# Superpixel attention block followed by a top-two mixture-of-experts feed-forward

A Trainium2 kernel in raw Bass, and a series of changes to it. Each change is traced through the code, then its result is given.

The kernel writes one instruction stream per engine and orders the streams with named semaphores. A first loop over the four images normalises `xt`, forms superpixel means in `sf`, softmaxes the pixel-to-superpixel affinities and stores them transposed in `affT`, with pooled features in `sft`. A straight section then runs the attention among superpixels, and a second image loop adds its projection to the pixels, normalises again and computes expert gates. The last loop takes 28 units of 448 pixels through four experts: the tensor engine runs both layers, ScalarE the Gelu and VectorE the low halves and the weighted sum, while SP loads and stores units. The eight banks of `ps` are reused throughout, and each reuse has to be ordered after the bank's last reader by counts on those semaphores.

## The inputs

The reference program's inputs, by name, type and shape:

~~~text
x: float32 [4, 96, 56, 56]
L0_conv_xl: float32 [1]
L0_conv_qkv_w: float32 [288, 96]
L0_conv_proj_w: float32 [96, 96]
L0_conv_proj_b: float32 [96]
L0_ffn_gate_w: float32 [96, 4]
L0_ffn_gate_b: float32 [4]
L0_ffn_w1: float32 [4, 96, 384]
L0_ffn_b1: float32 [4, 384]
L0_ffn_w2: float32 [4, 384, 96]
L0_ffn_b2: float32 [4, 96]
~~~

## The kernel

This version passes the check below.

~~~python
from contextlib import ExitStack
import numpy as np
import concourse.bass as bass
from concourse import mybir
F32 = mybir.dt.float32
F16 = mybir.dt.float16
ALU = mybir.AluOpType
ACT = mybir.ActivationFunctionType
AX = mybir.AxisListType
B, C, H, W = 4, 96, 56, 56
SP = 8
G = H // SP
GP = G + 2
N = G * G
K9 = 3 * GP
PT = 2 * W
TU = SP * W // PT
UT = TU * PT
U = B * G
T = G * TU
IMG = H * W
TOK = B * IMG
HEADS = 8
HD = C // HEADS
E = 4
HID = 4 * C
CH = HID // 128
CB = C + 1
WS = 64.0
BANK = 512
ZONE = 32
NEG = -1.0e30
def constants():
    p = np.arange(128)
    cell = (p % W) // SP + 1
    col = np.arange(GP)
    near = np.where(np.abs(col[None] - cell[:, None]) <= 1, 0.0, NEG)
    mean = (col[None] == cell[:, None]) / float(SP * SP)
    e = np.arange(E)
    below = np.tile((e[None, :] < e[:, None]).reshape(1, E * E), (128, 1))
    rank = np.tile((e - 1.5)[None], (128, 1))
    table = np.concatenate([np.eye(128), np.tile(near, (1, 3)), mean, below, rank], axis=1)
    inner = np.zeros((GP, GP))
    inner[1:-1, 1:-1] = 1.0
    row = np.tile(np.concatenate([inner.reshape(-1), np.zeros(9)]), (1, B))
    return table.astype(np.float32), row.astype(np.float32)
AW = GP * GP + 9
def build(nc, x, table, inner, wqkv, wproj, bproj, gate_w, gate_b, w1, b1, w2, b2, mid, gates, out):
    with ExitStack() as ctx:
        def sb(name, shape, dt=F32):
            return ctx.enter_context(nc.sbuf_tensor(name, shape, dt))
        def sem(name):
            return ctx.enter_context(nc.semaphore(name))
        tab = sb("tab", [128, table.shape[1]])
        o = 0
        ident = tab[:, 0:128]
        o = 128
        near = tab[:, o:o + K9]
        o += K9
        cellmean = tab[:, o:o + GP]
        o += GP
        below = tab[:, o:o + E * E]
        o += E * E
        rankmax = tab[:, o:o + E]
        ident16 = sb("ident16", [128, 128], F16)
        wqkv_sb = sb("wqkv_sb", [C, 3 * C])
        wproj_sb = sb("wproj_sb", [CB, C])
        gate_hi = sb("gate_hi", [CB, E], F16)
        gate_lo = sb("gate_lo", [CB, E], F16)
        w1_hi = sb("w1_hi", [CB, E * HID], F16)
        w1_lo = sb("w1_lo", [CB, E * HID], F16)
        w2_hi = sb("w2_hi", [128, E * CH, C], F16)
        w2_lo = sb("w2_lo", [128, E * CH, C], F16)
        b2_sb = sb("b2_sb", [C, E])
        gate_st = sb("gate_st", [CB, E])
        xc = sb("xc", [C, 2, IMG])
        xt = sb("xt", [PT, 2, T, CB])
        st = sb("st", [PT, T, 6])
        mom = sb("mom", [PT, 5, T])
        rstd = sb("rstd", [PT, T])
        minus_half = sb("minus_half", [PT, 1])
        sf = sb("sf", [C, GP * GP])
        aff = sb("aff", [PT, T, K9])
        affs = sb("affs", [PT, 2, T])
        aff16 = sb("aff16", [PT, T, 3 * ZONE], F16)
        affT = sb("affT", [3 * ZONE, TOK], F16)
        sft = sb("sft", [CB, B * N])
        zeros = sb("zeros", [PT, CB])
        sftT = sb("sftT", [N, B, C])
        srec = sb("srec", [N, B])
        sfn = sb("sfn", [C, B, N])
        q = sb("q", [HD, HEADS, B * N])
        k = sb("k", [HD, HEADS, B * N])
        vT = sb("vT", [N, B, C])
        xh = sb("xh", [CB, TOK], F16)
        xl = sb("xl", [CB, TOK], F16)
        ao = sb("ao", [N, B, C])
        aoT = sb("aoT", [CB, B, AW])
        so = sb("so", [3 * ZONE, U, C], F16)
        asm = sb("asm", [N, 3, B * HEADS])
        gl = sb("gl", [PT, T, E])
        gs = sb("gs", [PT, 4, T])
        gc = sb("gc", [PT, T, E * E])
        ga = sb("ga", [PT, 2, T, E])
        gT = sb("gT", [T * E, PT])
        big = sb("big", [128, 8 * CH * UT], F16)
        w1_st = big[0:CB, 0:2 * E * HID].bitcast(F32)
        w2_st = big[:, 2 * E * HID:2 * E * HID + 2 * E * CH * C].bitcast(F32)
        prob = big[0:N, 0:2 * B * HEADS * N].bitcast(F32).rearrange("p (b h n) -> p b h n", b=B, h=HEADS)
        probT = big[0:N, 2 * B * HEADS * N:4 * B * HEADS * N].bitcast(F32).rearrange(
            "p (b h n) -> p b h n", b=B, h=HEADS)
        HW_ = CH * UT
        h32 = [big[:, 2 * i * HW_:2 * (i + 1) * HW_].bitcast(F32).rearrange("p (c n) -> p c n", c=CH)
               for i in range(2)]
        hh = [big[:, (4 + i) * HW_:(5 + i) * HW_].rearrange("p (c n) -> p c n", c=CH) for i in range(2)]
        hl = [big[:, (6 + i) * HW_:(7 + i) * HW_].rearrange("p (c n) -> p c n", c=CH) for i in range(2)]
        spare = xc[:, :, :].rearrange("p a n -> p (a n)")
        assert E * UT * 2 + UT * 6 <= 2 * IMG
        gb = [spare[:, i * E * UT:(i + 1) * E * UT].rearrange("p (e n) -> p e n", e=E) for i in range(2)]
        o = 2 * E * UT
        tb = [spare[:, o + i * UT:o + (i + 1) * UT] for i in range(2)]
        res = [spare[:, o + (2 + i) * UT:o + (3 + i) * UT] for i in range(2)]
        acc = [spare[:, o + (4 + i) * UT:o + (5 + i) * UT] for i in range(2)]
        ps = ctx.enter_context(nc.psum_tensor("ps", [128, 8, BANK], F32))
        names = """consts_in x_in0 x_in1 init_done pool_init weights_ready split_step
            xT_done xT_copied moments_ready rstd_ready xn_ready sf_done sf_ready xnC_done xnC_ready
            logits_done shifted exp_ready aff_ready aff_hi aff_lo sft_done sft_ready affT_done affT_ready
            attn_pe attn_dve attn_act attn_step norm1_step norm3_step
            pix_done mid_ready mid_stored tT_done tT_copied x2_ready x2C_done xh_ready xl_ready
            gate_done gate_shifted gate_exp gate_ready gT_done gT_copied gates_out
            z_done hh_ready h_ready hl_ready y_done y_free unit_in0 unit_in1 part_ready sum_ready res_ready
            out_stored0 out_stored1""".split()
        S = {n: sem(n) for n in names}
        N_CONST = 11
        block = ctx.enter_context(nc.Block())
        def images(eng):
            with eng.Fori(0, B // 2) as pair:
                for par in range(2):
                    yield pair * 2 + par, par
        def unit_cols(u):
            return bass.ds(u * UT, UT)
        def rowcols(b, r):
            return bass.ds(b * IMG + r * UT, UT)
        def store_mid(sp, b):
            sp.wait_ge(S["mid_ready"], G * (b + 1))
            sp.dma_start(mid[:, b * IMG:(b + 1) * IMG], xc[:, b % 2, :]).then_inc(S["mid_stored"], 16)
        @block.sync
        def _(sp):
            def load_image(b):
                sp.dma_start(xc[:, b % 2, :], x[:, b * IMG:(b + 1) * IMG]).then_inc(S[f"x_in{b % 2}"], 16)
            load_image(0)
            for dst, src in ((tab[:], table), (wqkv_sb[:], wqkv), (wproj_sb[0:C, :], wproj),
                             (wproj_sb[C:CB, :], bproj), (gate_st[0:C, :], gate_w), (gate_st[C:CB, :], gate_b),
                             (w1_st[0:C, :], w1), (w1_st[C:CB, :], b1), (w2_st, w2), (b2_sb[:], b2)):
                sp.dma_start(dst, src).then_inc(S["consts_in"], 16)
            load_image(1)
            sp.wait_ge(S["init_done"], 1)
            sp.dma_start(aoT[C:CB, :, :], inner.rearrange("o (b n) -> o b n", b=B)).then_inc(S["consts_in"], 16)
            for b in range(2, B):
                sp.wait_ge(S["logits_done"], b - 1)
                load_image(b)
            for b in range(B):
                if b < 2:
                    sp.wait_ge(S["logits_done"], b + 3)
                else:
                    sp.wait_ge(S["tT_done"], G * (b - 1))
                    sp.wait_ge(S["mid_stored"], 16 * (b - 1))
                load_image(b)
                if b >= 1:
                    store_mid(sp, b - 1)
            store_mid(sp, B - 1)
            sp.wait_ge(S["mid_stored"], 16 * B)
            sp.wait_ge(S["gates_out"], 16 * B)
            sp.wait_ge(S["tT_done"], G * B)
            def load_unit(u, par):
                sp.dma_start(tb[par], mid[:, unit_cols(u)]).then_inc(S[f"unit_in{par}"], 16)
                sp.dma_start(gb[par], gates[:, unit_cols(u)].unsqueeze(0).to_broadcast([C, E, UT])
                             ).then_inc(S[f"unit_in{par}"], 16)
            def store_unit(u, par):
                sp.wait_ge(S["res_ready"], u + 1)
                sp.dma_start(out[:, unit_cols(u)], res[par]).then_inc(S[f"out_stored{par}"], 16)
            load_unit(0, 0)
            load_unit(1, 1)
            with sp.Fori(0, U // 2 - 1) as pair:
                for par in range(2):
                    store_unit(pair * 2 + par, par)
                    load_unit(pair * 2 + par + 2, par)
            for par in range(2):
                store_unit(U - 2 + par, par)
            for par in range(2):
                sp.wait_ge(S[f"out_stored{par}"], 16 * (U // 2))
        @block.gpsimd
        def _(pool):
            for n, (what, value) in enumerate(((xt[:, :, :, C:CB], 1.0), (minus_half[:], -0.5),
                                               (xh[C:CB, :], 1.0), (xl[C:CB, :], 0.0))):
                pool.memset(what, value).then_inc(S["pool_init"], 1)
                pool.wait_ge(S["pool_init"], n + 1)
            with pool.Fori(0, 2 * B) as n:
                pool.wait_ge(S["moments_ready"], n + 1)
                pool.tensor_tensor(rstd[:], mom[:, 4, :], minus_half[:].to_broadcast([PT, T]),
                                   ALU.pow).then_inc(S["rstd_ready"], 1)
        @block.scalar
        def _(act):
            act.wait_ge(S["init_done"], 1)
            for b, par in images(act):
                for r in range(G):
                    act.wait_ge(S["xT_done"], b * G + (r + 1))
                    act.copy(xt[:, par, r * TU:(r + 1) * TU, 0:C],
                             ps[0:PT, (G * par + r) % 2, 0:TU * C].rearrange("p (t c) -> p t c", t=TU)
                             ).then_inc(S["xT_copied"], 1)
                for r in range(G):
                    act.wait_ge(S["xnC_done"], b * G + (r + 1))
                    act.copy(xc[:, par, r * UT:(r + 1) * UT], ps[0:C, 3 + (G * par + r) % 2, 0:UT]
                             ).then_inc(S["xnC_ready"], 1)
                act.wait_ge(S["shifted"], b + 1)
                act.activation(aff[:], aff[:], ACT.Exp, scale=float(C) ** -0.5).then_inc(S["exp_ready"], 1)
                act.wait_ge(S["aff_ready"], b + 1)
                for zone in (0, 2):
                    act.copy(aff16[:, :, zone * ZONE:zone * ZONE + K9], aff[:]).then_inc(S["aff_hi"], 1)
                for r in range(G):
                    act.wait_ge(S["affT_done"], b * G + (r + 1))
                    act.copy(affT[:, rowcols(b, r)],
                             ps[0:3 * ZONE, (G * par + r) % 2, 0:UT // 2].bitcast(F16)
                             ).then_inc(S["affT_ready"], 1)
            act.wait_ge(S["attn_pe"], 3)
            act.copy(k[:].rearrange("p (a h) n -> p a (h n)", h=2), ps[0:HD, 4:8, 0:2 * B * N]
                     ).then_inc(S["attn_act"], 1)
            act.wait_ge(S["attn_dve"], 5)
            act.activation(prob, prob, ACT.Exp, scale=float(HD) ** -0.5).then_inc(S["attn_act"], 1)
            for b, par in images(act):
                for r in range(G):
                    act.wait_ge(S["tT_done"], b * G + (r + 1))
                    act.copy(xt[:, par, r * TU:(r + 1) * TU, 0:C],
                             ps[0:PT, 2 + (G * par + r) % 2, 0:TU * C].rearrange("p (t c) -> p t c", t=TU)
                             ).then_inc(S["tT_copied"], 1)
                for r in range(G):
                    act.wait_ge(S["x2C_done"], b * G + (r + 1))
                    act.copy(xh[0:C, rowcols(b, r)], ps[0:C, 4 + (G * par + r) % 2, 0:UT]
                             ).then_inc(S["xh_ready"], 1)
                act.wait_ge(S["gate_shifted"], b + 1)
                act.activation(gl[:], gl[:], ACT.Exp, scale=1.0 / WS).then_inc(S["gate_exp"], 1)
                act.wait_ge(S["gT_done"], b + 1)
                act.copy(gT[:], ps[0:T * E, 7, 0:PT]).then_inc(S["gT_copied"], 1)
                act.wait_ge(S["gT_copied"], b + 1)
                act.dma_start(gates[:, bass.ds(b * IMG, IMG)].rearrange("e (t p) -> t e p", p=PT),
                              gT[:]).then_inc(S["gates_out"], 16)
                act.wait_ge(S["gates_out"], b * 16 + 16)
            with act.Fori(0, U) as u:
                for e in range(E):
                    z = ps[:, CH * (e % 2):CH * (e % 2) + CH, 0:UT]
                    act.wait_ge(S["z_done"], u * E + (e + 1))
                    act.wait_ge(S["y_done"], u * E + e)
                    act.activation(hh[e % 2], z, ACT.Gelu, scale=1.0 / WS).then_inc(S["hh_ready"], 1)
                    act.activation(h32[e % 2], z, ACT.Gelu, scale=1.0 / WS).then_inc(S["h_ready"], 1)
        @block.vector
        def _(dve):
            class Steps:
                def __init__(self, name):
                    self.sem, self.base, self.n = S[name], 0, 0
                def image(self, b, per):
                    assert self.n in (0, per), self.n
                    self.base, self.n = b * per, 0
                def mark(self, ins):
                    ins.then_inc(self.sem, 1)
                    self.n += 1
                def settle(self):
                    dve.wait_ge(self.sem, self.base + self.n)
                def link(self, ins):
                    self.mark(ins)
                    self.settle()
            s = Steps("split_step")
            s.mark(dve.memset(sf[:], 0.0))
            s.mark(dve.memset(zeros[:], 0.0))
            s.mark(dve.memset(aff16[:], 0.0))
            s.mark(dve.memset(so[:], 0.0))
            dve.memset(asm[:, 0, :], 0.0).then_inc(S["y_done"], 1)
            for bank in range(2):
                dve.memset(asm[:, 1 + bank, :], 0.0).then_inc(S["y_free"], 1)
            s.settle()
            dve.memset(aoT[:], 0.0).then_inc(S["init_done"], 1)
            dve.wait_ge(S["consts_in"], 16 * N_CONST)
            s.mark(dve.tensor_copy(ident16[:], ident))
            for hi, lo, src in ((gate_hi[:], gate_lo[:], gate_st[:]), (w1_hi[:], w1_lo[:], w1_st),
                                (w2_hi[:].rearrange("p a c -> p (a c)"), w2_lo[:].rearrange("p a c -> p (a c)"),
                                 w2_st)):
                s.link(dve.tensor_scalar(hi, src, WS, None, ALU.mult))
                s.mark(dve.scalar_tensor_tensor(out=lo, in0=src, scalar=WS, in1=hi, op0=ALU.mult,
                                                op1=ALU.subtract))
            s.settle()
            dve.tensor_scalar(b2_sb[:], b2_sb[:], WS, None, ALU.mult).then_inc(S["weights_ready"], 1)
            dve.wait_ge(S["weights_ready"], 1)
            dve.wait_ge(S["pool_init"], 4)
            def moments(s, eps):
                me, mo, qe, qo = (st[:, :, i] for i in (1, 4, 2, 5))
                s.mark(dve.tensor_tensor(mom[:, 1, :], me, mo, ALU.subtract))
                s.mark(dve.tensor_tensor(mom[:, 0, :], me, mo, ALU.add))
                s.link(dve.tensor_tensor(mom[:, 2, :], qe, qo, ALU.add))
                s.mark(dve.scalar_tensor_tensor(out=mom[:, 3, :], in0=mom[:, 1, :], scalar=0.25,
                                                in1=mom[:, 1, :], op0=ALU.mult, op1=ALU.mult))
                s.mark(dve.tensor_scalar(mom[:, 0, :], mom[:, 0, :], 0.5, None, ALU.mult))
                s.link(dve.tensor_scalar(mom[:, 2, :], mom[:, 2, :], 1.0 / C, eps, ALU.mult, ALU.add))
                dve.tensor_tensor(mom[:, 4, :], mom[:, 3, :], mom[:, 2, :], ALU.add).then_inc(
                    S["moments_ready"], 1)
            def statistics(s, b, par, copied):
                for r in range(G):
                    dve.wait_ge(copied, b * G + (r + 1))
                    for j in range(TU):
                        ins = dve.bn_stats(st[:, r * TU + j, :], xt[:, par, r * TU + j, 0:C])
                s.link(ins)
            def normalise(par, ready):
                for r in range(G):
                    for t in range(r * TU, (r + 1) * TU):
                        ins = dve.tensor_scalar(xt[:, par, t, 0:C], xt[:, par, t, 0:C], mom[:, 0, t:t + 1],
                                                rstd[:, t:t + 1], ALU.subtract, ALU.mult)
                    ins.then_inc(ready, 1)
            s = Steps("norm1_step")
            for b, par in images(dve):
                s.image(b, 12)
                statistics(s, b, par, S["xT_copied"])
                moments(s, 1e-6)
                dve.wait_ge(S["rstd_ready"], b + 1)
                normalise(par, S["xn_ready"])
                dve.wait_ge(S["sf_done"], b + 1)
                dve.tensor_copy(sf[:, GP:GP * (G + 1)], ps[0:C, 2, 0:G * GP]).then_inc(S["sf_ready"], 1)
                dve.wait_ge(S["logits_done"], b + 1)
                cut = 4 * TU
                for bank, t0, t1 in ((5, 0, cut), (6, cut, T)):
                    s.mark(dve.tensor_tensor(
                        aff[:, t0:t1, :],
                        ps[0:PT, bank, 0:(t1 - t0) * K9].rearrange("p (t n) -> p t n", n=K9),
                        near[0:PT, :].unsqueeze(1).to_broadcast([PT, t1 - t0, K9]), ALU.add))
                s.settle()
                s.link(dve.tensor_reduce(affs[:, 0, :], aff[:], AX.X, ALU.max))
                dve.tensor_tensor(aff[:], aff[:], affs[:, 0, :].unsqueeze(2).to_broadcast([PT, T, K9]),
                                  ALU.subtract).then_inc(S["shifted"], 1)
                dve.wait_ge(S["exp_ready"], b + 1)
                s.link(dve.tensor_reduce(affs[:, 1, :], aff[:], AX.X, ALU.add))
                s.link(dve.reciprocal(affs[:, 1, :], affs[:, 1, :]))
                dve.tensor_tensor(aff[:], aff[:], affs[:, 1, :].unsqueeze(2).to_broadcast([PT, T, K9]),
                                  ALU.mult).then_inc(S["aff_ready"], 1)
                dve.wait_ge(S["aff_hi"], b * 2 + 1)
                dve.tensor_tensor(aff16[:, :, ZONE:ZONE + K9], aff[:], aff16[:, :, 0:K9],
                                  ALU.subtract).then_inc(S["aff_lo"], 1)
                dve.wait_ge(S["sft_done"], b + 1)
                dve.tensor_copy(sft[:, bass.ds(b * N, N)].rearrange("p (i j) -> p i j", j=G),
                                ps[0:CB, 7, 0:GP * GP].rearrange("p (i j) -> p i j", j=GP)[:, 1:G + 1, 1:G + 1]
                                ).then_inc(S["sft_ready"], 1)
            s.image(0, 12)
            s = Steps("attn_step")
            def grid(bank, rows, cols, n):
                return ps[0:rows, bank, 0:n * cols].rearrange("p (b c) -> p b c", b=n)
            dve.wait_ge(S["attn_pe"], 1)
            sT = grid(0, N, CB, B)
            s.link(dve.tensor_scalar(srec[:], sT[:, :, C], 1e-12, None, ALU.add))
            s.link(dve.reciprocal(srec[:], srec[:]))
            dve.tensor_tensor(sftT[:], sT[:, :, 0:C], srec[:].unsqueeze(2).to_broadcast([N, B, C]),
                              ALU.mult).then_inc(S["attn_dve"], 1)
            dve.wait_ge(S["attn_pe"], 2)
            dve.tensor_copy(sfn[:], grid(1, C, N, B)).then_inc(S["attn_dve"], 1)
            dve.wait_ge(S["attn_pe"], 3)
            dve.tensor_copy(q[:].rearrange("p (a h) n -> p a (h n)", h=2), ps[0:HD, 0:4, 0:2 * B * N]
                            ).then_inc(S["attn_dve"], 1)
            dve.wait_ge(S["attn_pe"], 4)
            dve.tensor_copy(vT[:], grid(0, N, C, B)).then_inc(S["attn_dve"], 1)
            dve.wait_ge(S["attn_pe"], 5)
            sc = ps[0:N, 4:8, 0:HEADS * N].rearrange("p b (h n) -> p b h n", h=HEADS)
            def stat(i):
                return asm[:, i, :].rearrange("p (b h) -> p b h", b=B)
            s.link(dve.tensor_reduce(stat(0), sc, AX.X, ALU.max))
            dve.tensor_tensor(prob, sc, stat(0).unsqueeze(3).to_broadcast([N, B, HEADS, N]),
                              ALU.subtract).then_inc(S["attn_dve"], 1)
            dve.wait_ge(S["attn_act"], 2)
            s.link(dve.tensor_reduce(stat(1), prob, AX.X, ALU.add))
            s.link(dve.reciprocal(asm[:, 2, :], asm[:, 1, :]))
            dve.wait_ge(S["attn_pe"], 6)
            dve.tensor_copy(probT.rearrange("p b h n -> p b (h n)"), ps[0:N, 0:4, 0:HEADS * N]
                            ).then_inc(S["attn_dve"], 1)
            dve.wait_ge(S["attn_pe"], 7)
            dve.tensor_tensor(ao[:].rearrange("p b (h d) -> p (b h) d", h=HEADS),
                              ps[0:N, 4, 0:B * C].rearrange("p (g d) -> p g d", d=HD),
                              asm[:, 2, :].unsqueeze(2).to_broadcast([N, B * HEADS, HD]),
                              ALU.mult).then_inc(S["attn_dve"], 1)
            dve.wait_ge(S["attn_pe"], 8)
            for b in range(B):
                ins = dve.tensor_copy(
                    aoT[0:C, b, 0:GP * GP].rearrange("p (i j) -> p i j", j=GP)[:, 1:G + 1, 1:G + 1],
                    ps[0:C, 5, b * N:(b + 1) * N].rearrange("p (i j) -> p i j", j=G))
            ins.then_inc(S["attn_dve"], 1)
            dve.wait_ge(S["attn_pe"], 9)
            full = BANK // C
            parts = [(0, U // full, 0, U // full * full, full), (U // full, U // full + 1, U // full * full, U, U % full)]
            for hi in (True, False):
                lo_, hi_ = (0, 3 * ZONE) if hi else (2 * ZONE, 3 * ZONE)
                for k0, k1, u0, u1, n in parts:
                    dst = so[lo_:hi_, u0:u1, :].rearrange("p (k n) c -> p k (n c)", n=n)
                    src = ps[lo_:hi_, k0:k1, 0:n * C]
                    if hi:
                        s.mark(dve.tensor_copy(dst, src))
                    else:
                        ins = dve.tensor_tensor(dst, src, dst, ALU.subtract)
                s.settle()
            ins.then_inc(S["attn_dve"], 1)
            s = Steps("norm3_step")
            for b, par in images(dve):
                s.image(b, 21)
                dve.wait_ge(S[f"x_in{par}"], b * 8 + (48 - 8 * par))
                for r in range(G):
                    dve.wait_ge(S["pix_done"], b * G + (r + 1))
                    cols = xc[:, par, r * UT:(r + 1) * UT]
                    dve.tensor_tensor(cols, cols, ps[0:C, (G * par + r) % 2, 0:UT], ALU.add
                                      ).then_inc(S["mid_ready"], 1)
                statistics(s, b, par, S["tT_copied"])
                moments(s, 1e-5)
                dve.wait_ge(S["rstd_ready"], b + (B + 1))
                normalise(par, S["x2_ready"])
                for r in range(G):
                    dve.wait_ge(S["xh_ready"], b * G + (r + 1))
                    dve.tensor_tensor(xl[0:C, rowcols(b, r)], ps[0:C, 4 + (G * par + r) % 2, 0:UT],
                                      xh[0:C, rowcols(b, r)], ALU.subtract).then_inc(S["xl_ready"], 1)
                dve.wait_ge(S["gate_done"], b + 1)
                raw = ps[0:PT, 6, 0:T * E].rearrange("p (t e) -> p t e", e=E)
                def over_experts(v):
                    return v.unsqueeze(2).to_broadcast([PT, T, E])
                s.link(dve.tensor_reduce(gs[:, 0, :], raw, AX.X, ALU.max))
                dve.tensor_tensor(gl[:], raw, over_experts(gs[:, 0, :]), ALU.subtract
                                  ).then_inc(S["gate_shifted"], 1)
                dve.wait_ge(S["gate_exp"], b + 1)
                s.link(dve.tensor_reduce(gs[:, 1, :], gl[:], AX.X, ALU.add))
                s.link(dve.reciprocal(gs[:, 1, :], gs[:, 1, :]))
                s.link(dve.tensor_tensor(gl[:], gl[:], over_experts(gs[:, 1, :]), ALU.mult))
                pair = gc[:].rearrange("p t (e j) -> p t e j", e=E)
                s.link(dve.tensor_tensor(pair, gl[:].unsqueeze(2).to_broadcast([PT, T, E, E]),
                                         gl[:].unsqueeze(3).to_broadcast([PT, T, E, E]), ALU.is_ge))
                s.link(dve.tensor_tensor(gc[:], gc[:], below[0:PT, :].unsqueeze(1).to_broadcast([PT, T, E * E]),
                                         ALU.mult))
                s.mark(dve.tensor_reduce(ga[:, 0, :, :], pair, AX.X, ALU.add))
                s.link(dve.tensor_reduce(ga[:, 1, :, :], gc[:].rearrange("p t (e j) -> p t j e", e=E), AX.X,
                                         ALU.add))
                s.link(dve.tensor_tensor(ga[:, 0, :, :], ga[:, 0, :, :], ga[:, 1, :, :], ALU.subtract))
                s.link(dve.tensor_tensor(ga[:, 0, :, :], ga[:, 0, :, :],
                                         rankmax[0:PT, :].unsqueeze(1).to_broadcast([PT, T, E]), ALU.is_lt))
                s.link(dve.tensor_tensor(gl[:], gl[:], ga[:, 0, :, :], ALU.mult))
                s.link(dve.tensor_reduce(gs[:, 2, :], gl[:], AX.X, ALU.add))
                s.link(dve.tensor_scalar(gs[:, 2, :], gs[:, 2, :], WS, WS * 1e-9, ALU.mult, ALU.add))
                s.link(dve.reciprocal(gs[:, 2, :], gs[:, 2, :]))
                dve.tensor_tensor(gl[:], gl[:], over_experts(gs[:, 2, :]), ALU.mult
                                  ).then_inc(S["gate_ready"], 1)
            s.image(0, 21)
            def low_part(i, e):
                dve.wait_ge(S["h_ready"], i + 1)
                dve.tensor_tensor(hl[e % 2], h32[e % 2], hh[e % 2], ALU.subtract).then_inc(S["hl_ready"], 1)
            def weigh(u, par, e):
                i = u * E + e
                if e == 0:
                    dve.wait_ge(S[f"unit_in{par}"], u * 16 + (32 - 16 * par))
                    dve.wait_ge(S[f"out_stored{par}"], u * 8 - 8 * par)
                dve.wait_ge(S["y_done"], i + 2)
                dst = res[par] if e == 0 else acc[e % 2]
                dve.scalar_tensor_tensor(out=dst, in0=ps[0:C, 6 + e % 2, 0:UT], scalar=b2_sb[:, e:e + 1],
                                         in1=gb[par][:, e, :], op0=ALU.add, op1=ALU.mult
                                         ).then_inc(S["y_free"], 1)
                if e == 0:
                    dve.wait_ge(S["y_free"], i + 3)
                    dve.tensor_tensor(res[par], res[par], tb[par], ALU.add).then_inc(S["sum_ready"], 1)
                else:
                    dve.wait_ge(S["y_free"], i + 3)
                    dve.wait_ge(S["sum_ready"], u * (E - 1) + e if e > 0 else 0)
                    dve.tensor_tensor(res[par], res[par], acc[e % 2], ALU.add).then_inc(
                        S["sum_ready" if e < E - 1 else "res_ready"], 1)
            low_part(0, 0)
            with dve.Fori(0, U // 2 - 1) as pair:
                for par in range(2):
                    for e in range(E):
                        u = pair * 2 + par
                        weigh(u, par, e)
                        low_part(u * E + e + 1, (e + 1) % E)
            for par in range(2):
                for e in range(E):
                    u = U - 2 + par
                    weigh(u, par, e)
                    if (par, e) != (1, E - 1):
                        low_part(u * E + e + 1, (e + 1) % E)
        @block.tensor
        def _(pe):
            pe.wait_ge(S["consts_in"], 16 * N_CONST)
            pe.wait_ge(S["weights_ready"], 1)
            for b, par in images(pe):
                pe.wait_ge(S[f"x_in{par}"], b * 8 + (16 - 8 * par))
                for r in range(G):
                    bank = (G * par + r) % 2
                    if r < 2:
                        pe.wait_ge(S["affT_ready"], b * G)
                    else:
                        pe.wait_ge(S["xT_copied"], b * G + (r - 1))
                    for j in range(TU):
                        c0 = r * UT + j * PT
                        ins = pe.transpose(ps[0:PT, bank, j * C:(j + 1) * C], xc[:, par, c0:c0 + PT],
                                           ident[0:C, 0:C])
                    ins.then_inc(S["xT_done"], 1)
                for r in range(G):
                    pe.wait_ge(S["xn_ready"], b * G + (r + 1))
                    if r == 0:
                        pe.wait_ge(S["sf_ready"], b)
                        pe.wait_ge(S["xnC_ready"], b * G)
                    if r >= 2:
                        pe.wait_ge(S["xnC_ready"], b * G + (r - 1))
                    for j in range(TU):
                        ins = pe.matmul(ps[0:C, 2, r * GP:(r + 1) * GP], xt[:, par, r * TU + j, 0:C],
                                        cellmean[0:PT, :], start=(j == 0), stop=(j == TU - 1))
                    if r == G - 1:
                        ins.then_inc(S["sf_done"], 1)
                    for j in range(TU):
                        ins = pe.transpose(ps[0:C, 3 + (G * par + r) % 2, j * PT:(j + 1) * PT],
                                           xt[:, par, r * TU + j, 0:C], ident[0:PT, 0:PT])
                    ins.then_inc(S["xnC_done"], 1)
                pe.wait_ge(S["sf_ready"], b + 1)
                pe.wait_ge(S["shifted"], b)
                for r in range(G):
                    pe.wait_ge(S["xnC_ready"], b * G + (r + 1))
                    for j in range(TU):
                        t = r % 4 * TU + j
                        c0 = r * UT + j * PT
                        ins = pe.matmul(ps[0:PT, 5 + r // 4, t * K9:(t + 1) * K9], xc[:, par, c0:c0 + PT],
                                        sf[:, r * GP:r * GP + K9], start=True, stop=True)
                ins.then_inc(S["logits_done"], 1)
                pe.wait_ge(S["aff_ready"], b + 1)
                pe.wait_ge(S["sft_ready"], b)
                pe.matmul(ps[0:CB, 7, 0:GP * GP], zeros[:], ident[0:PT, 0:GP * GP], start=True, stop=False,
                          skip_group_check=True)
                for t in range(T):
                    r = t // TU
                    ins = pe.matmul(ps[0:CB, 7, r * GP:r * GP + K9], xt[:, par, t, :], aff[:, t, :],
                                    start=False, stop=(t == T - 1), skip_group_check=True)
                ins.then_inc(S["sft_done"], 1)
                pe.wait_ge(S["aff_hi"], b * 2 + 2)
                pe.wait_ge(S["aff_lo"], b + 1)
                for r in range(G):
                    if r < 2:
                        pe.wait_ge(S["xT_copied"], b * G + G)
                    else:
                        pe.wait_ge(S["affT_ready"], b * G + (r - 1))
                    for j in range(TU):
                        ins = pe.transpose(ps[0:3 * ZONE, (G * par + r) % 2,
                                              j * PT // 2:(j + 1) * PT // 2].bitcast(F16),
                                           aff16[:, r * TU + j, :], ident16[0:PT, 0:PT])
                    ins.then_inc(S["affT_done"], 1)
            pe.wait_ge(S["sft_ready"], B)
            pe.wait_ge(S["affT_ready"], U)
            for b in range(B):
                ins = pe.transpose(ps[0:N, 0, b * CB:(b + 1) * CB], sft[:, b * N:(b + 1) * N], ident[0:CB, 0:CB])
            ins.then_inc(S["attn_pe"], 1)
            pe.wait_ge(S["attn_dve"], 1)
            for b in range(B):
                ins = pe.transpose(ps[0:C, 1, b * N:(b + 1) * N], sftT[:, b, :], ident[0:N, 0:N])
            ins.then_inc(S["attn_pe"], 1)
            pe.wait_ge(S["attn_dve"], 2)
            for which in range(2):
                for h in range(HEADS):
                    w0 = which * C + h * HD
                    ins = pe.matmul(ps[0:HD, 4 * which + h // 2, h % 2 * B * N:(h % 2 + 1) * B * N],
                                    wqkv_sb[:, w0:w0 + HD], sfn[:].rearrange("p b n -> p (b n)"),
                                    start=True, stop=True)
            ins.then_inc(S["attn_pe"], 1)
            pe.wait_ge(S["attn_dve"], 3)
            for b in range(B):
                ins = pe.matmul(ps[0:N, 0, b * C:(b + 1) * C], sfn[:, b, :], wqkv_sb[:, 2 * C:3 * C],
                                start=True, stop=True)
            ins.then_inc(S["attn_pe"], 1)
            pe.wait_ge(S["attn_act"], 1)
            for b in range(B):
                for h in range(HEADS):
                    ins = pe.matmul(ps[0:N, 4 + b, h * N:(h + 1) * N], q[:, h, b * N:(b + 1) * N],
                                    k[:, h, b * N:(b + 1) * N], start=True, stop=True)
            ins.then_inc(S["attn_pe"], 1)
            pe.wait_ge(S["attn_dve"], 4)
            pe.wait_ge(S["attn_act"], 2)
            for b in range(B):
                for h in range(HEADS):
                    ins = pe.transpose(ps[0:N, b, h * N:(h + 1) * N], prob[:, b, h, :], ident[0:N, 0:N])
            ins.then_inc(S["attn_pe"], 1)
            pe.wait_ge(S["attn_dve"], 6)
            for b in range(B):
                for h in range(HEADS):
                    c0 = b * C + h * HD
                    ins = pe.matmul(ps[0:N, 4, c0:c0 + HD], probT[:, b, h, :], vT[:, b, h * HD:(h + 1) * HD],
                                    start=True, stop=True)
            ins.then_inc(S["attn_pe"], 1)
            pe.wait_ge(S["attn_dve"], 7)
            for b in range(B):
                ins = pe.transpose(ps[0:C, 5, b * N:(b + 1) * N], ao[:, b, :], ident[0:N, 0:N])
            ins.then_inc(S["attn_pe"], 1)
            pe.wait_ge(S["attn_dve"], 8)
            for u in range(U):
                b, r = divmod(u, G)
                n = BANK // C
                for zone in range(3):
                    ins = pe.matmul(ps[zone * ZONE:(zone + 1) * ZONE, u // n, u % n * C:(u % n + 1) * C],
                                    aoT[:, b, r * GP:r * GP + ZONE], wproj_sb[:], start=True, stop=True)
            ins.then_inc(S["attn_pe"], 1)
            pe.wait_ge(S["attn_dve"], 9)
            def gate_tiles(b, par, r):
                pe.wait_ge(S["xl_ready"], b * G + (r + 1))
                for j in range(TU):
                    t = r * TU + j
                    passes = ((xh, gate_hi), (xl, gate_hi), (xh, gate_lo), (xl, gate_lo))
                    for i, (xx, ww) in enumerate(passes):
                        ins = pe.matmul(ps[0:PT, 6, t * E:(t + 1) * E], xx[:, bass.ds(b * IMG + t * PT, PT)],
                                        ww[:], start=(i == 0), stop=(i == 3))
                return ins
            def transpose_mid(b, par, r):
                pe.wait_ge(S["mid_ready"], b * G + (r + 1))
                if r < 2:
                    pe.wait_ge(S["tT_copied"], b * G)
                else:
                    pe.wait_ge(S["tT_copied"], b * G + (r - 1))
                for j in range(TU):
                    c0 = r * UT + j * PT
                    ins = pe.transpose(ps[0:PT, 2 + (G * par + r) % 2, j * C:(j + 1) * C],
                                       xc[:, par, c0:c0 + PT], ident[0:C, 0:C])
                ins.then_inc(S["tT_done"], 1)
            for b, par in images(pe):
                for r in range(G):
                    if r < 2:
                        pe.wait_ge(S["mid_ready"], b * G)
                    else:
                        pe.wait_ge(S["mid_ready"], b * G + (r - 1))
                    pe.matmul(ps[0:C, (G * par + r) % 2, 0:UT], so[:, b * G + r, :], affT[:, rowcols(b, r)],
                              start=True, stop=True).then_inc(S["pix_done"], 1)
                    if r >= 1:
                        transpose_mid(b, par, r - 1)
                transpose_mid(b, par, G - 1)
                for r in range(G):
                    pe.wait_ge(S["x2_ready"], b * G + (r + 1))
                    if r < 2:
                        pe.wait_ge(S["xl_ready"], b * G)
                    else:
                        pe.wait_ge(S["xl_ready"], b * G + (r - 1))
                    for j in range(TU):
                        ins = pe.transpose(ps[0:C, 4 + (G * par + r) % 2, j * PT:(j + 1) * PT],
                                           xt[:, par, r * TU + j, 0:C], ident[0:PT, 0:PT])
                    ins.then_inc(S["x2C_done"], 1)
                    if r == 0:
                        pe.wait_ge(S["gate_shifted"], b)
                    else:
                        gate_tiles(b, par, r - 1)
                gate_tiles(b, par, G - 1).then_inc(S["gate_done"], 1)
                pe.wait_ge(S["gate_ready"], b + 1)
                pe.wait_ge(S["gT_copied"], b)
                pe.transpose(ps[0:T * E, 7, 0:PT], gl[:].rearrange("p t e -> p (t e)"), ident[0:PT, 0:PT]
                             ).then_inc(S["gT_done"], 1)
            def first_layer(u, e):
                for c in range(CH):
                    w0 = e * HID + c * 128
                    for i, (ww, xx) in enumerate(((w1_hi, xh), (w1_hi, xl), (w1_lo, xh))):
                        ins = pe.matmul(ps[:, CH * (e % 2) + c, 0:UT], ww[:, w0:w0 + 128], xx[:, unit_cols(u)],
                                        start=(i == 0), stop=(i == 2))
                ins.then_inc(S["z_done"], 1)
            def second_layer(u, e):
                i = u * E + e
                y = ps[0:C, 6 + e % 2, 0:UT]
                pe.wait_ge(S["y_free"], i + 1)
                pe.wait_ge(S["hh_ready"], i + 1)
                for c in range(CH):
                    pe.matmul(y, w2_hi[:, e * CH + c, :], hh[e % 2][:, c, :], start=(c == 0), stop=False)
                    pe.matmul(y, w2_lo[:, e * CH + c, :], hh[e % 2][:, c, :], start=False, stop=False)
                pe.wait_ge(S["hl_ready"], i + 1)
                for c in range(CH):
                    ins = pe.matmul(y, w2_hi[:, e * CH + c, :], hl[e % 2][:, c, :], start=False,
                                    stop=(c == CH - 1))
                ins.then_inc(S["y_done"], 1)
            def unit(u, last):
                for e in range(E):
                    if e < E - 1 or not last:
                        v, f = (u, e + 1) if e < E - 1 else (u + 1, 0)
                        pe.wait_ge(S["h_ready"], u * E + e)
                        first_layer(v, f)
                    second_layer(u, e)
            pe.wait_ge(S["gT_copied"], B)
            first_layer(0, 0)
            with pe.Fori(0, U - 1) as u:
                unit(u, False)
            unit(U - 1, True)
def kernel(x, L0_conv_xl, L0_conv_qkv_w, L0_conv_proj_w, L0_conv_proj_b, L0_ffn_gate_w, L0_ffn_gate_b, L0_ffn_w1,
           L0_ffn_b1, L0_ffn_w2, L0_ffn_b2):
    import concourse.bacc as bacc
    from concourse.bass_utils import run_bass_kernel_spmd
    def lay(a):
        return np.ascontiguousarray(np.asarray(a))
    table, inner = constants()
    wqkv = np.asarray(L0_conv_qkv_w).reshape(HEADS, 3, HD, C).transpose(3, 1, 0, 2).reshape(C, 3 * C)
    arrays = {
        "x": lay(np.asarray(x).transpose(1, 0, 2, 3).reshape(C, TOK)),
        "table": table,
        "inner": inner,
        "wqkv": lay(wqkv),
        "wproj": lay(np.asarray(L0_conv_proj_w).T),
        "bproj": lay(L0_conv_proj_b).reshape(1, C),
        "gate_w": lay(L0_ffn_gate_w),
        "gate_b": lay(L0_ffn_gate_b).reshape(1, E),
        "w1": lay(np.asarray(L0_ffn_w1).transpose(1, 0, 2).reshape(C, E * HID)),
        "b1": lay(L0_ffn_b1).reshape(1, E * HID),
        "w2": lay(np.asarray(L0_ffn_w2).reshape(E, CH, 128, C).transpose(2, 0, 1, 3).reshape(128, E * CH * C)),
        "b2": lay(np.asarray(L0_ffn_b2).T),
    }
    nc = bacc.Bacc("TRN2", target_bir_lowering=False, num_devices=1)
    args = [nc.dram_tensor(n, a.shape, mybir.dt.from_np(a.dtype), kind="ExternalInput").ap()
            for n, a in arrays.items()]
    mid = nc.dram_tensor("mid", [C, TOK], F32, kind="Internal").ap()
    gates = nc.dram_tensor("gates", [E, TOK], F32, kind="Internal").ap()
    out = nc.dram_tensor("out", [C, TOK], F32, kind="ExternalOutput").ap()
    build(nc, *args, mid, gates, out)
    r = run_bass_kernel_spmd(nc, [arrays], core_ids=[0])
    return r.results[0]["out"].reshape(C, B, H, W).transpose(1, 0, 2, 3)
~~~

## The check

Each version is built for the chip and then run in the instruction-level simulator with its race detector on. The run must end, and the outputs must be finite and agree with the reference within bounds. A version can fail by a data race (a PSUM bank conflict among them), a semaphore race, a deadlock, NaN or inf, wrong values, a read of memory that it has not written, or a refusal by the build. The simulator fills memory that was never written with NaN and refuses most reads of bytes that still belong to an earlier tile.

## Change 1, to the kernel above

~~~diff
--- before.py
+++ after.py
@@ -191,10 +191,11 @@
                 sp.wait_ge(S[f"out_stored{par}"], 16 * (U // 2))
         @block.gpsimd
         def _(pool):
-            for n, (what, value) in enumerate(((xt[:, :, :, C:CB], 1.0), (minus_half[:], -0.5),
-                                               (xh[C:CB, :], 1.0), (xl[C:CB, :], 0.0))):
-                pool.memset(what, value).then_inc(S["pool_init"], 1)
-                pool.wait_ge(S["pool_init"], n + 1)
+            pool.memset(xt[:, :, :, C:CB], 1.0).then_inc(S["pool_init"], 1)
+            pool.memset(minus_half[:], -0.5).then_inc(S["pool_init"], 1)
+            pool.memset(xh[C:CB, :], 1.0).then_inc(S["pool_init"], 1)
+            pool.memset(xl[C:CB, :], 0.0).then_inc(S["pool_init"], 1)
+            pool.wait_ge(S["pool_init"], 4)
             with pool.Fori(0, 2 * B) as n:
                 pool.wait_ge(S["moments_ready"], n + 1)
                 pool.tensor_tensor(rstd[:], mom[:, 4, :], minus_half[:].to_broadcast([PT, T]),
@@ -592,10 +593,10 @@
             pe.wait_ge(S["attn_dve"], 8)
             for u in range(U):
                 b, r = divmod(u, G)
+                cols = aoT[:, b, r * GP:r * GP + ZONE].unsqueeze(1).to_broadcast([CB, 3, ZONE])
                 n = BANK // C
-                for zone in range(3):
-                    ins = pe.matmul(ps[zone * ZONE:(zone + 1) * ZONE, u // n, u % n * C:(u % n + 1) * C],
-                                    aoT[:, b, r * GP:r * GP + ZONE], wproj_sb[:], start=True, stop=True)
+                ins = pe.matmul(ps[0:3 * ZONE, u // n, u % n * C:(u % n + 1) * C], cols, wproj_sb[:],
+                                start=True, stop=True)
             ins.then_inc(S["attn_pe"], 1)
             pe.wait_ge(S["attn_dve"], 9)
             def gate_tiles(b, par, r):
~~~

The change drops the waits between the four Pool memsets in favour of one wait at the end, and replaces the three zone matmuls of the projection by one matmul whose stationary operand repeats the `aoT` columns. Two things are to be checked: whether the four memsets need no order among themselves, and whether the repeated `cols` put the same 32 rows in each zone of `ps`.

The four memsets write four separate places: column `C:CB` of `xt`, `minus_half`, row 96 of `xh` and row 96 of `xl`. The Trainium skill's "GPSIMD Engine Reference" says that consecutive Pool instructions are no barrier between the Q7 cores. Here no two of the memsets share bytes, which leaves open whether they need an order among themselves. Each memset adds one to `pool_init`, and the Pool loop that reads `minus_half` stands behind the wait for 4, so that read is ordered after all four.

`aoT[:, b, r * GP:r * GP + ZONE]` has 97 partitions and one free dim of step 1 and count 32. `.unsqueeze(1).to_broadcast([CB, 3, ZONE])` puts a dim of step 0 and count 3 outside it. The two would merge into one dim of 96 only if the outer step were 32, and it is 0.

The stationary operand `cols` therefore keeps two free dims, while the build takes a stationary operand only as a [K, M] pattern with one. The 96 columns name the right rows, but the matmul is refused before anything runs.

Verdict: the build refuses it.

Result: the version was refused by the build.

~~~text
AssertionError: matmul: the stationary operand (lhsT) lowers to [[360, 97], [0, 3], [1, 32]], which must be a [K, M] pattern with exactly one free dimension (got 3 dims including the partition dim); slice or rearrange lhsT so its free dims merge (the compiler back end: "RHS AP can only have one free dimension")
  line 712, in kernel: build(nc, *args, mid, gates, out)
  line 484, in build: @block.tensor
  line 598, in _: ins = pe.matmul(ps[0:3 * ZONE, u // n, u % n * C:(u % n + 1) * C], cols, wproj_sb[:],
~~~

## Change 2, to the kernel above

~~~diff
--- before.py
+++ after.py
@@ -645,9 +645,9 @@
                         gate_tiles(b, par, r - 1)
                 gate_tiles(b, par, G - 1).then_inc(S["gate_done"], 1)
                 pe.wait_ge(S["gate_ready"], b + 1)
-                pe.wait_ge(S["gT_copied"], b)
                 pe.transpose(ps[0:T * E, 7, 0:PT], gl[:].rearrange("p t e -> p (t e)"), ident[0:PT, 0:PT]
                              ).then_inc(S["gT_done"], 1)
+                pe.wait_ge(S["gT_copied"], b + 1)
             def first_layer(u, e):
                 for c in range(CH):
                     w0 = e * HID + c * 128
@@ -672,10 +672,9 @@
                 for e in range(E):
                     if e < E - 1 or not last:
                         v, f = (u, e + 1) if e < E - 1 else (u + 1, 0)
-                        pe.wait_ge(S["h_ready"], u * E + e)
+                        pe.wait_ge(S["h_ready"], u * E + e + 1)
                         first_layer(v, f)
                     second_layer(u, e)
-            pe.wait_ge(S["gT_copied"], B)
             first_layer(0, 0)
             with pe.Fori(0, U - 1) as u:
                 unit(u, False)
~~~

The change moves the tensor engine's `gT_copied` wait to the end of each image, one count higher, and raises by one the `h_ready` count awaited before `first_layer` in `unit`. Two things are to be checked: whether `gT_copied` still orders every later write of bank 7 after the copy to `gT`, and whether `h_ready` can reach the new count without work the tensor engine issues after that wait.

Bank 7 takes each image's gate transpose, and `act.copy(gT[:], ps[0:T * E, 7, 0:PT])` reads it and adds one to `gT_copied`. The later writers are the next image's transpose and `second_layer` for odd `e`, whose `y` lies in bank `6 + e % 2`. Image b's transpose stands behind the wait for b at the end of image b - 1, and `first_layer(0, 0)` behind the wait for 4 at the end of image 3. The copy itself needs `gT_done` at b + 1, from the transpose issued just before the wait. Order and reach both hold.

Let i be `u * E + e`. `h_ready` gains one per ScalarE step, so the new count i + 1 asks for step i. That step needs `z_done` at i + 1: `first_layer(0, 0)` and i more first layers are already issued. It also needs `y_done` at i: with the initial 1 from VectorE, that is second layers 0 to i - 2, all issued earlier. Those wait only for VectorE and ScalarE steps of lower index. `second_layer(u, e)` itself is not needed, so no circle forms.

Verdict: it passes the check.

Result: the version passed the check.

## Change 3, on top of change 2

~~~diff
--- before.py
+++ after.py
@@ -188,7 +188,7 @@
             for par in range(2):
                 store_unit(U - 2 + par, par)
             for par in range(2):
-                sp.wait_ge(S[f"out_stored{par}"], 16 * (U // 2))
+                sp.wait_ge(S[f"out_stored{par}"], 16 * (U // 2) + 1)
         @block.gpsimd
         def _(pool):
             for n, (what, value) in enumerate(((xt[:, :, :, C:CB], 1.0), (minus_half[:], -0.5),
@@ -245,11 +245,12 @@
                 act.dma_start(gates[:, bass.ds(b * IMG, IMG)].rearrange("e (t p) -> t e p", p=PT),
                               gT[:]).then_inc(S["gates_out"], 16)
                 act.wait_ge(S["gates_out"], b * 16 + 16)
-            with act.Fori(0, U) as u:
-                for e in range(E):
+            with act.Fori(0, U, 4) as u4:
+                for ue in range(4 * E):
+                    u, e = u4 + ue // E, ue % E
                     z = ps[:, CH * (e % 2):CH * (e % 2) + CH, 0:UT]
                     act.wait_ge(S["z_done"], u * E + (e + 1))
-                    act.wait_ge(S["y_done"], u * E + e)
+                    act.wait_ge(S["y_done"], u * E + e + 1)
                     act.activation(hh[e % 2], z, ACT.Gelu, scale=1.0 / WS).then_inc(S["hh_ready"], 1)
                     act.activation(h32[e % 2], z, ACT.Gelu, scale=1.0 / WS).then_inc(S["h_ready"], 1)
         @block.vector
@@ -273,9 +274,9 @@
             s.mark(dve.memset(zeros[:], 0.0))
             s.mark(dve.memset(aff16[:], 0.0))
             s.mark(dve.memset(so[:], 0.0))
-            dve.memset(asm[:, 0, :], 0.0).then_inc(S["y_done"], 1)
-            for bank in range(2):
-                dve.memset(asm[:, 1 + bank, :], 0.0).then_inc(S["y_free"], 1)
+            for n, (name, start) in enumerate((("y_done", 2), ("y_free", 2), ("h_ready", 1), ("out_stored0", 1),
+                                               ("out_stored1", 1))):
+                dve.memset(asm[:, 0, n:n + 1], 0.0).then_inc(S[name], start)
             s.settle()
             dve.memset(aoT[:], 0.0).then_inc(S["init_done"], 1)
             dve.wait_ge(S["consts_in"], 16 * N_CONST)
@@ -447,14 +448,14 @@
                                   ).then_inc(S["gate_ready"], 1)
             s.image(0, 21)
             def low_part(i, e):
-                dve.wait_ge(S["h_ready"], i + 1)
+                dve.wait_ge(S["h_ready"], i + 2)
                 dve.tensor_tensor(hl[e % 2], h32[e % 2], hh[e % 2], ALU.subtract).then_inc(S["hl_ready"], 1)
             def weigh(u, par, e):
                 i = u * E + e
                 if e == 0:
                     dve.wait_ge(S[f"unit_in{par}"], u * 16 + (32 - 16 * par))
-                    dve.wait_ge(S[f"out_stored{par}"], u * 8 - 8 * par)
-                dve.wait_ge(S["y_done"], i + 2)
+                    dve.wait_ge(S[f"out_stored{par}"], u * 8 - 8 * par + 1)
+                dve.wait_ge(S["y_done"], i + 3)
                 dst = res[par] if e == 0 else acc[e % 2]
                 dve.scalar_tensor_tensor(out=dst, in0=ps[0:C, 6 + e % 2, 0:UT], scalar=b2_sb[:, e:e + 1],
                                          in1=gb[par][:, e, :], op0=ALU.add, op1=ALU.mult
@@ -514,7 +515,6 @@
                                            xt[:, par, r * TU + j, 0:C], ident[0:PT, 0:PT])
                     ins.then_inc(S["xnC_done"], 1)
                 pe.wait_ge(S["sf_ready"], b + 1)
-                pe.wait_ge(S["shifted"], b)
                 for r in range(G):
                     pe.wait_ge(S["xnC_ready"], b * G + (r + 1))
                     for j in range(TU):
@@ -609,9 +609,7 @@
                 return ins
             def transpose_mid(b, par, r):
                 pe.wait_ge(S["mid_ready"], b * G + (r + 1))
-                if r < 2:
-                    pe.wait_ge(S["tT_copied"], b * G)
-                else:
+                if r >= 2:
                     pe.wait_ge(S["tT_copied"], b * G + (r - 1))
                 for j in range(TU):
                     c0 = r * UT + j * PT
@@ -620,9 +618,7 @@
                 ins.then_inc(S["tT_done"], 1)
             for b, par in images(pe):
                 for r in range(G):
-                    if r < 2:
-                        pe.wait_ge(S["mid_ready"], b * G)
-                    else:
+                    if r >= 2:
                         pe.wait_ge(S["mid_ready"], b * G + (r - 1))
                     pe.matmul(ps[0:C, (G * par + r) % 2, 0:UT], so[:, b * G + r, :], affT[:, rowcols(b, r)],
                               start=True, stop=True).then_inc(S["pix_done"], 1)
@@ -631,17 +627,13 @@
                 transpose_mid(b, par, G - 1)
                 for r in range(G):
                     pe.wait_ge(S["x2_ready"], b * G + (r + 1))
-                    if r < 2:
-                        pe.wait_ge(S["xl_ready"], b * G)
-                    else:
+                    if r >= 2:
                         pe.wait_ge(S["xl_ready"], b * G + (r - 1))
                     for j in range(TU):
                         ins = pe.transpose(ps[0:C, 4 + (G * par + r) % 2, j * PT:(j + 1) * PT],
                                            xt[:, par, r * TU + j, 0:C], ident[0:PT, 0:PT])
                     ins.then_inc(S["x2C_done"], 1)
-                    if r == 0:
-                        pe.wait_ge(S["gate_shifted"], b)
-                    else:
+                    if r >= 1:
                         gate_tiles(b, par, r - 1)
                 gate_tiles(b, par, G - 1).then_inc(S["gate_done"], 1)
                 pe.wait_ge(S["gate_ready"], b + 1)
~~~

The change seeds `y_done`, `y_free`, `h_ready` and both `out_stored` semaphores with starting counts, shifts several waits, unrolls the ScalarE expert loop by four units and deletes cross-image tensor-engine waits. Two things are to be checked: whether every wait on a seeded semaphore, shifted or not, still stands for the completions it needs, and whether other waits order each reused `ps` bank after its last reader.

Let i be `u * E + e`. `y_done` starts at 2 instead of 1, and its waits ask for i + 1 and i + 3 instead of i and i + 2, so they stand for the same second layers. `y_free` still starts at 2. `h_ready` starts at 1: `low_part` at i + 2 means steps 0 to i, and the unshifted i + 1 in `unit` means steps 0 to i - 1. Step i - 1 used the three banks that the first layer of step i + 1 rewrites. Each `out_stored` starts at 1, so its waits ask for 1 plus 16 per earlier store, and 225 is 1 + 14 × 16. Each of these waits still stands for the completions it needs, and the unrolled loop visits the same 112 steps.

The deleted waits asked for 0 in image 0. For later images, image b - 1 already passed `aff_ready` b (banks 5 and 6 read for `aff`), `mid_ready` 7b (banks 0, 1), `x2_ready` 7b, which follows VectorE's wait on `tT_copied` 7b (banks 2, 3), `xl_ready` 7b (banks 4, 5) and `gate_ready` b (bank 6). Every reused bank has been read.

Verdict: it passes the check.

Result: the version passed the check.

## Change 4, on top of change 3

~~~diff
--- before.py
+++ after.py
@@ -489,9 +489,7 @@
                 pe.wait_ge(S[f"x_in{par}"], b * 8 + (16 - 8 * par))
                 for r in range(G):
                     bank = (G * par + r) % 2
-                    if r < 2:
-                        pe.wait_ge(S["affT_ready"], b * G)
-                    else:
+                    if r >= 2:
                         pe.wait_ge(S["xT_copied"], b * G + (r - 1))
                     for j in range(TU):
                         c0 = r * UT + j * PT
@@ -500,9 +498,6 @@
                     ins.then_inc(S["xT_done"], 1)
                 for r in range(G):
                     pe.wait_ge(S["xn_ready"], b * G + (r + 1))
-                    if r == 0:
-                        pe.wait_ge(S["sf_ready"], b)
-                        pe.wait_ge(S["xnC_ready"], b * G)
                     if r >= 2:
                         pe.wait_ge(S["xnC_ready"], b * G + (r - 1))
                     for j in range(TU):
@@ -524,7 +519,6 @@
                                         sf[:, r * GP:r * GP + K9], start=True, stop=True)
                 ins.then_inc(S["logits_done"], 1)
                 pe.wait_ge(S["aff_ready"], b + 1)
-                pe.wait_ge(S["sft_ready"], b)
                 pe.matmul(ps[0:CB, 7, 0:GP * GP], zeros[:], ident[0:PT, 0:GP * GP], start=True, stop=False,
                           skip_group_check=True)
                 for t in range(T):
@@ -544,8 +538,8 @@
                                               j * PT // 2:(j + 1) * PT // 2].bitcast(F16),
                                            aff16[:, r * TU + j, :], ident16[0:PT, 0:PT])
                     ins.then_inc(S["affT_done"], 1)
-            pe.wait_ge(S["sft_ready"], B)
-            pe.wait_ge(S["affT_ready"], U)
+                pe.wait_ge(S["sft_ready"], b + 1)
+                pe.wait_ge(S["affT_ready"], b * G + G)
             for b in range(B):
                 ins = pe.transpose(ps[0:N, 0, b * CB:(b + 1) * CB], sft[:, b * N:(b + 1) * N], ident[0:CB, 0:CB])
             ins.then_inc(S["attn_pe"], 1)
~~~

The change deletes the tensor engine's waits on earlier images in the first image loop and waits for `sft_ready` and `affT_ready` at the end of each image. Two things are to be checked: whether the waits left order the reuse of banks 0 to 4 and 7 after the previous image's readers, and whether the end-of-image counts are reachable from work already issued.

In image b, from 1 on, the first transposes write banks 0 and 1, last read by ScalarE's seven copies into `affT`. The new `pe.wait_ge(S["affT_ready"], b * G + G)` of image b - 1 asks for 7b, so all of those copies are done. Bank 2 was read by the copy into `sf`, and the tensor engine passed `sf_ready` at b before the logits of image b - 1. Banks 3 and 4 were read by the copies into `xc`, and that logits loop passed `xnC_ready` up to 7b. Bank 7 was read by the copy into `sft`, covered by the new `sft_ready` wait at b. Image 0 lost only waits for 0.

At the end of image b, `sft_ready` at b + 1 needs `sft_done` from the last of 28 matmuls, issued earlier. `affT_ready` at 7b + 7 needs seven ScalarE copies, fed by seven transpose groups also issued earlier. Those groups wait for `aff_hi`, `aff_lo`, `xT_copied` and earlier copies of the same image. Both counts are reached without image b + 1, and image 3 ends at 4 and 28.

Verdict: it passes the check.

Result: the version passed the check.

## Change 5, on top of change 3

~~~diff
--- before.py
+++ after.py
@@ -524,7 +524,6 @@
                                         sf[:, r * GP:r * GP + K9], start=True, stop=True)
                 ins.then_inc(S["logits_done"], 1)
                 pe.wait_ge(S["aff_ready"], b + 1)
-                pe.wait_ge(S["sft_ready"], b)
                 pe.matmul(ps[0:CB, 7, 0:GP * GP], zeros[:], ident[0:PT, 0:GP * GP], start=True, stop=False,
                           skip_group_check=True)
                 for t in range(T):
@@ -544,8 +543,8 @@
                                               j * PT // 2:(j + 1) * PT // 2].bitcast(F16),
                                            aff16[:, r * TU + j, :], ident16[0:PT, 0:PT])
                     ins.then_inc(S["affT_done"], 1)
-            pe.wait_ge(S["sft_ready"], B)
-            pe.wait_ge(S["affT_ready"], U)
+                pe.wait_ge(S["sft_ready"], b + 1)
+                pe.wait_ge(S["affT_ready"], b * G + G)
             for b in range(B):
                 ins = pe.transpose(ps[0:N, 0, b * CB:(b + 1) * CB], sft[:, b * N:(b + 1) * N], ident[0:CB, 0:CB])
             ins.then_inc(S["attn_pe"], 1)
~~~

The change takes out the `sft_ready` wait ahead of the matmul with `zeros` and awaits `sft_ready` and `affT_ready` once per image instead of once after the loop. Two things are to be checked: whether VectorE and ScalarE can bring both semaphores to the per-image counts before the next image is issued, and whether bank 7 is read into `sft` before it is cleared again.

At the end of image b the tensor engine now asks for `sft_ready` at b + 1 and `affT_ready` at 7b + 7. VectorE's copy into `sft` waits for `sft_done` at b + 1, which the last of the 28 accumulating matmuls gives; the subtraction ahead of it needs `aff_hi` at 2b + 1, from ScalarE's first copy into `aff16`. ScalarE's seven copies into `affT` wait for `affT_done` up to 7b + 7, from transposes issued before the new waits. The last transpose group asks only for 7b + 5 copies. Neither engine waits for an instruction of image b + 1 before these increments, so the counts arrive.

Bank 7 is cleared by the matmul with `zeros[:]`, and its reader is the copy into `sft`, one increment of `sft_ready` each. Before image b's clearing the tensor engine has passed the wait of image b - 1, which demands b increments, so that image's copy is complete. Image 0 has no earlier copy, and its deleted wait asked for 0. The attention transposes that follow the loop start with 4 and 28 reached, the former `B` and `U`.

Verdict: it passes the check.

Result: the version passed the check.

## Change 6, to the kernel above

~~~diff
--- before.py
+++ after.py
@@ -609,9 +609,7 @@
                 return ins
             def transpose_mid(b, par, r):
                 pe.wait_ge(S["mid_ready"], b * G + (r + 1))
-                if r < 2:
-                    pe.wait_ge(S["tT_copied"], b * G)
-                else:
+                if r >= 2:
                     pe.wait_ge(S["tT_copied"], b * G + (r - 1))
                 for j in range(TU):
                     c0 = r * UT + j * PT
@@ -620,9 +618,7 @@
                 ins.then_inc(S["tT_done"], 1)
             for b, par in images(pe):
                 for r in range(G):
-                    if r < 2:
-                        pe.wait_ge(S["mid_ready"], b * G)
-                    else:
+                    if r >= 2:
                         pe.wait_ge(S["mid_ready"], b * G + (r - 1))
                     pe.matmul(ps[0:C, (G * par + r) % 2, 0:UT], so[:, b * G + r, :], affT[:, rowcols(b, r)],
                               start=True, stop=True).then_inc(S["pix_done"], 1)
~~~

The change removes, for the first two row groups of each image, the tensor engine's `tT_copied` wait in `transpose_mid` and its `mid_ready` wait before the pixel matmul. Two things are to be checked: whether other waits order the new transposes in banks 2 and 3 after ScalarE's copies to `xt`, and whether they order the new matmuls in banks 0 and 1 after VectorE's additions into `xc`.

`transpose_mid` of image b writes banks 2 and 3, and ScalarE's copies out of them add to `tT_copied`, seven per image. VectorE's `statistics` in image b - 1 waits for `tT_copied` up to 7b, and only behind that does `normalise` add to `x2_ready`; the Trainium skill's "PSUM — Partial Sum Buffer" states that VectorE's queue is strict FIFO. The tensor engine's transposes of image b - 1 wait for `x2_ready` up to 7b. So before image b begins, all seven copies are done, and the deleted wait for 7b added nothing.

The pixel matmul of image b writes banks 0 and 1, read by VectorE's `dve.tensor_tensor(cols, cols, ps[0:C, (G * par + r) % 2, 0:UT], ALU.add`, which adds one to `mid_ready`. In image b - 1, `transpose_mid(b, par, G - 1)` waited for `mid_ready` at 7(b - 1) + 7, which is 7b, so all seven additions are done. Both deleted waits asked for 0 in image 0, where `attn_dve` at 9 covers the earlier readers. Groups 2 to 6 keep their own waits.

Verdict: it passes the check.

Result: the version passed the check.

## Change 7, to the kernel above

~~~diff
--- before.py
+++ after.py
@@ -631,17 +631,13 @@
                 transpose_mid(b, par, G - 1)
                 for r in range(G):
                     pe.wait_ge(S["x2_ready"], b * G + (r + 1))
-                    if r < 2:
-                        pe.wait_ge(S["xl_ready"], b * G)
-                    else:
+                    if r >= 2:
                         pe.wait_ge(S["xl_ready"], b * G + (r - 1))
                     for j in range(TU):
                         ins = pe.transpose(ps[0:C, 4 + (G * par + r) % 2, j * PT:(j + 1) * PT],
                                            xt[:, par, r * TU + j, 0:C], ident[0:PT, 0:PT])
                     ins.then_inc(S["x2C_done"], 1)
-                    if r == 0:
-                        pe.wait_ge(S["gate_shifted"], b)
-                    else:
+                    if r >= 1:
                         gate_tiles(b, par, r - 1)
                 gate_tiles(b, par, G - 1).then_inc(S["gate_done"], 1)
                 pe.wait_ge(S["gate_ready"], b + 1)
~~~

The change removes the tensor engine's `xl_ready` wait for the first two row groups of each image and its `gate_shifted` wait before that image's gate matmuls. Two things are to be checked: whether other waits order the transposes into banks 4 and 5 after the previous image's reads for `xh` and `xl`, and whether bank 6 is rewritten only after VectorE has read the previous logits.

The transposes of `xt` for image b write banks 4 and 5. ScalarE reads them for `xh` and VectorE for `xl`; each VectorE subtraction waits for its `xh_ready` count first, so an increment of `xl_ready` stands for both reads. In image b - 1, `gate_tiles(b, par, G - 1)` waited for `xl_ready` at 7(b - 1) + 7, which is 7b. The deleted wait for groups 0 and 1 asked for that same 7b, already passed. Groups 2 to 6 still wait for the group two earlier.

Bank 6 is written by the gate matmuls and read as `raw`, first by the maximum and then by the subtraction that adds to `gate_shifted`. VectorE goes on to wait for `gate_exp`, which ScalarE raises only after `gate_shifted`, and ends the image by adding to `gate_ready`. The tensor engine passes `pe.wait_ge(S["gate_ready"], b + 1)` before each gate transpose, so image b - 1 ended with `gate_ready` at b and both reads of bank 6 done. For image 0 both deleted waits asked for 0, behind `attn_dve` at 9.

Verdict: it passes the check.

Result: the version passed the check.
